# A change to a kernel

A Trainium2 kernel in raw Bass. Each change is traced through the code before it is run; then its result is given, and at the end why.

## The inputs

From the reference program:

~~~python
kernel_name = 'mk_gnn_ffn_d1_gnn_r32_94fe14'
~~~

The reference program's inputs, by name, type and shape:

~~~text
x: float32 [625, 512]
src: int32 [20000]
dst: int32 [20000]
L0_gnn_W: float32 [512, 512]
L0_gnn_b_w: float32 [512]
L0_gnn_a: float32 [1024]
L0_gnn_b_a: float32 []
L0_ffn_Wr: float32 [512, 8]
L0_ffn_br: float32 [8]
L0_ffn_W1: float32 [8, 512, 512]
L0_ffn_b1: float32 [8, 512]
L0_ffn_W2: float32 [8, 512, 512]
L0_ffn_b2: float32 [8, 512]
~~~

## The kernel

This version passes the check below. Parts that the changes do not touch are left out, as marked.

~~~python
from contextlib import ExitStack
import concourse.bass as bass
from concourse import mybir
F32 = mybir.dt.float32
BF16 = mybir.dt.bfloat16
F32R = mybir.dt.float32r
I32 = mybir.dt.int32
U32 = mybir.dt.uint32
ALU = mybir.AluOpType
ACT = mybir.ActivationFunctionType
AX_X = mybir.AxisListType.X
N = 625
D = 512
E = 20000
NE = 8
NB = 5
BP = N // NB
KB = D // 128
EPS = 1e-5
SLOPE = 0.2
MAX_W = 3e38
MIN_DEN = 1e-38
CH = 125
NCH = E // CH
EP = NCH // 2
SW = BP + 1
WC = 114
WINDOWS = [(14, 90)] * 2 + [(6, 106)] * 2 + [(2, 114)] * 8 + [(6, 106)] * 2 + [(14, 90)] * 2
SAME_WINDOW = ((slice(0, 8, 7), 0), (slice(1, 7, 5), 2), (slice(2, 6), 4))
GN = 100
NG = -(-N // GN)
NP = NG * GN
GW = GN * NB
BAT = 10
NBAT = -(-NCH // BAT)
EARLY_AGG = (152,) * NB
BUSY_START = 13
BEFORE_ORDER = 5
EVICT_AT = {3: (0, 1), 9: (2,), 10: (3,), 11: (4,), 12: (5,), 13: (6,)}
SMALL_AFTER = 10
STATS_AT = {1: 2, 2: 3, 4: 4}
W_TURNS = (2, 3, 0, 1)
RB = 8
XW = 112
RING = RB * BAT
OHW = SW + WC
CAP = 128
ROUNDS = -(-N // CAP)
ROW = D + 5
GATE, TOK, MEAN, VAR, RSTD = D, D + 1, D + 2, D + 3, D + 4
HALF = D // 2
BASE_L, SD, SS_HIGH, SS_LOW, LOGIT, ONE = 0, NE, NE + 1, NE + 2, NE + 3, 2 * NE + 3
H0 = ONE + 1
HW0 = H0 + HALF
HXW = HW0 + HALF
AGG0 = NE + 1
NCAT = 3 + NE
FAR = 65536.0
BASE = 4096.0
ROUND = 1.5 * 2.0 ** 23
NO_TOKEN = 1 << 20
SPLIT_FROM = 0
NEAR = 2
WBUF = 4
def window_start(c):
    return c // 32 * (32 * CH * N * NB // E) + c % 32 // 8 * 156 + c % 8 // 2 * 39 + c % 2 * 20 - 48
IDENTITY, BANDS, ONES_B, PADDING, ORDER = range(1, 6)
def gnn_ffn(nc, x, src, dst, w_gnn, b_w, a, b_a, w_r, b_r, w1, b1, w2, b2, out):
    ctx = ExitStack()
    with ctx:
        offset = {}
        def sb(name, shape, dt=F32):
            offset[name] = -(-nc.sbuf_base // 32) * 32
            return ctx.enter_context(nc.sbuf_tensor(name, shape, dt))
        def over(host, skip, name, shape):
            return nc.alloc_sbuf_tensor_at(name, shape, F32R, offset=offset[host] + 4 * skip)
        def sem(name):
            return ctx.enter_context(nc.semaphore(name))
        rows = sb("rows", [BP, NB, ROW])
        xn = sb("xn", [BP, NB, D])
        xnT = sb("xnT", [128, KB, N])
        hx = sb("hx", [BP, NB, HXW])
        wexp_xsT = sb("wexp_xsT", [128, NB * NP])
# ... lines 84 to 96 left out
        bias = wt_fill[0:BP, 2 * 1024 + 128:2 * 1024 + 128 + HXW]
# ... lines 98 to 106 left out
        w1_sb = sb("w1_sb", [128, WBUF, KB, D])
        w2_sb = sb("w2_sb", [128, WBUF, KB, D])
        ring_xs = sb("ring_xs", [128, RING * OHW // 2])
        ring = ring_xs[:, :].bitcast(BF16).rearrange("p (s w) -> p s w", s=RING)
        xs = ring_xs[:, 0:NE * ROW].rearrange("p (e r) -> p e r", e=NE)
        b2_bc = ring_xs[:, NE * ROW:NE * (ROW + D)].rearrange("p (e n) -> p e n", e=NE)
        hot_near = ring_xs[0:BP, NE * (ROW + D):NE * (ROW + D) + NB * NEAR * CAP].rearrange("p (b n) -> p b n", b=NB)
        xs_n, xsT, h1T = (wexp_xsT[:, i * 2 * D:(i + 1) * 2 * D] for i in range(3))
        xs_n = xs_n.rearrange("p (s n) -> p s n", s=2)
        xsT = xsT.rearrange("p (s k n) -> p s k n", s=2, k=KB)
        h1T = h1T.rearrange("p (s k n) -> p s k n", s=2, k=KB)
        w2_hi = [over("xnT", 0, "w2_hi0", [128, KB, D]), over("wg", 0, "w2_hi1", [128, KB, D])]
        h1_hi = over("wt_fill", 0, "h1_hi", [128, 2, KB, CAP])
# ... lines 120 to 138 left out
        lower = sb("lower", [BP, BP], BF16)
        bad = sb("bad", [128, 6])
        bad_limit = sb("bad_limit", [128, 6])
        flags = sb("flags", [1, 2], I32)
        stats = sb("stats", [BP, 2, 6])
        mv = sb("mv", [BP, NB, 2])
        rstd1 = sb("rstd1", [BP, NB])
        vare = sb("vare", [BP, 2, NB])
        std1 = sb("std1", [BP, NB])
        base_l = sb("base_l", [BP, NB, NE])
        minus_half = sb("minus_half", [BP, 1])
        shift1 = sb("shift1", [BP, 2, NB])
        warm = sb("warm", [BP, 1])
# ... lines 152 to 158 left out
        emin = sb("emin", [BP, NB])
        hot = sb("hot", [BP, NB, NE], BF16)
        gate_e = sb("gate_e", [BP, NB, NE])
        gsum = sb("gsum", [BP, NB])
        prod = sb("prod", [BP, NB, NE])
        rank = sb("rank", [BP, NB])
        over = sb("over", [BP, NB])
        under = sb("under", [BP, NB])
        slot_i = sb("slot_i", [BP, NB], I32)
        slot_f = sb("slot_f", [BP, NB])
        novr = sb("novr", [BP, 1])
        xs_dram = nc.dram_tensor("xs_dram", [NE * CAP, ROW], F32, kind="Internal").ap()
        pairs = [ctx.enter_context(nc.psum_tensor(f"pair{i}", [128, 2, 512], F32)) for i in range(4)]
# ... lines 172 to 191 left out
        near_bank = [pb[2], pb[5]]
# ... lines 193 to 223 left out
        var_ready = sem("var_ready")
# ... lines 225 to 252 left out
        x2_ready = sem("x2_ready")
# ... lines 254 to 258 left out
        gates_exp = sem("gates_exp")
# ... lines 260 to 267 left out
        gen_used = sem("gen_used")
        gen_counted = sem("gen_counted")
        gen_wt = sem("gen_wt")
        first_redone = sem("first_redone")
        agg_half = sem("agg_half")
        agg_done = sem("agg_done")
        xn2_ready = sem("xn2_ready")
        hot_near_made = sem("hot_near_made")
        near_placed = [sem(f"near_placed{i}") for i in range(NEAR)]
        over_made = sem("over_made")
        over_summed = sem("over_summed")
        over_flag = sem("over_flag")
        slots_ready = sem("slots_ready")
        slot_f_ready = sem("slot_f_ready")
        rows_scattered = sem("rows_scattered")
# ... lines 283 to 285 left out
        xsT_ready = sem("xsT_ready")
# ... lines 287 to 301 left out
        def rows_of(t, b, w=D):
            return t[b * BP:(b + 1) * BP, 0:w]
        SPLIT = range(SPLIT_FROM, NE)
        HALVES = [(0, 1), (1, 1), (0, 0), (1, 0), (2, 0), (3, 0), (4, 0), (2, 1), (3, 1), (4, 1)]
        def copies(b, t):
            return HALVES.index((b, t)) + 1
        @block.sync
        def _(sp):
            def load_x(b):
                sp.dma_start(rows[0:XW, b, 0:D], x[b * BP:b * BP + XW, :]).then_inc(x_loaded[b], 16)
# ... lines 312 to 328 left out
            def load_weights(r, e):
                n = r * NE + e
                if not (isinstance(n, int) and n < WBUF):
                    sp.wait_ge(l2_done, n - WBUF + 1)
                sp.dma_start(w1_sb[:, e % WBUF, :, :],
                             w1[e].rearrange("(k p) f -> p k f", p=128)).then_inc(w_loaded[e], 16)
                sp.dma_start(w2_sb[:, e % WBUF, :, :],
                             w2[e].rearrange("(k p) f -> p k f", p=128)).then_inc(w_loaded[e], 16)
            def load_slots(r):
                sp.wait_ge(rows_scattered, (r + 1) * (16 * NB))
                for e in (2, 0, 3, 1, *range(4, NE)):
                    sp.dma_start(xs[:, e, :], xs_dram[e * CAP:(e + 1) * CAP, :]).then_inc(xs_loaded[e], 16)
# ... lines 341 to 358 left out
        def _(pool):
            chain = [0]
            def link(ins):
                chain[0] += 1
                ins.then_inc(pool_chain, 1)
                pool.wait_ge(pool_chain, chain[0])
# ... lines 365 to 383 left out
            def inv_std(b):
                pool.wait_ge(var_ready, b + 1)
                nc.gpsimd.tensor_tensor(rstd1[:, b:b + 1], vare[:, 0, b:b + 1], minus_half[:, :], ALU.pow).then_inc(rstd_ready, 1)
            for b in range(3):
                inv_std(b)
            pool.wait_ge(ba_loaded, 16)
            nc.gpsimd.tensor_scalar(ba_part[:, 0:1], ba_bc[:, :], 1.0 - SLOPE, None, ALU.mult)
            nc.gpsimd.tensor_scalar(ba_part[:, 1:2], ba_bc[:, :], SLOPE, None, ALU.mult).then_inc(ba_parts_made, 1)
            for b in range(3, NB):
                inv_std(b)
            nc.gpsimd.memset(zeros_b[:, :], 0.0)
            nc.gpsimd.memset(ones_b[:, :], 1.0).then_inc(consts_made, 1)
            pool.wait_ge(wx_copied, 1)
            nc.gpsimd.memset(wexp[:, :, N:NP], 0.0).then_inc(consts_made, 1)
            pool.wait_ge(br_loaded, 16)
            nc.gpsimd.tensor_scalar(minus_br[:, :], br_bc[:, :], -1.0, None, ALU.mult).then_inc(minus_br_made, 1)
            pool.wait_ge(rstd_ready, NB)
            link(nc.gpsimd.tensor_tensor(std1[:, :], vare[:, 0, :], rstd1[:, :], ALU.mult))
            pool.wait_ge(h_copied, 2 * NB)
            nc.gpsimd.tensor_tensor(base_l[:, :, :], hx[:, :, BASE_L:BASE_L + NE],
                                    std1[:, :].unsqueeze(2).to_broadcast([BP, NB, NE]), ALU.mult).then_inc(base_scaled, 1)
# ... lines 405 to 407 left out
            nc.gpsimd.iota(iota_g[:, :], pattern=[[1, GW]], base=0, channel_multiplier=0,
                           allow_small_or_imprecise_dtypes=True)
            link(nc.gpsimd.memset(lower[:, :], 1.0))
            nc.gpsimd.affine_select(out=lower[:, :], in_=lower[:, :], compare_op=ALU.is_gt, fill=0.0,
                                    base=0, pattern=[[1, BP]], channel_multiplier=-1).then_inc(consts_made, 1)
            def inv_std2(b):
                pool.wait_ge(var_ready, NB + b + 1)
                link(nc.gpsimd.tensor_tensor(rows[:, b, RSTD:RSTD + 1], vare[:, 1, b:b + 1], minus_half[:, :], ALU.pow))
                pool.sem_inc(rstd_ready, 1)
                nc.gpsimd.tensor_scalar(shift1[:, 1, b:b + 1], rows[:, b, MEAN:MEAN + 1], rows[:, b, RSTD:RSTD + 1],
                                        -1.0, ALU.mult, ALU.mult).then_inc(shift_ready, 1)
            slot_bound = pool.to_reg(NE * CAP - 1)
            token_bound = pool.to_reg(N - 1)
            def scatter_rows(r, b):
                pool.wait_ge(slots_ready, r * NB + b + 1)
                pool.sem_inc(pool_gate, 1)
                pool.indirect_dma_start(
                    out=xs_dram, out_offset=bass.IndirectOffsetOnAxis(ap=slot_i[:, b:b + 1].bitcast(U32), axis=0),
                    in_=rows[:, b, :], in_offset=None, bounds_check=slot_bound,
                    oob_is_err=False).then_inc(rows_scattered, 16)
            def scatter_out(r):
                for e in range(NE):
                    pool.wait_ge(y_ready, r * NE + e + 1)
                    pool.sem_inc(pool_gate, 1)
                    pool.indirect_dma_start(
                        out=out, out_offset=bass.IndirectOffsetOnAxis(ap=xs[:, e, TOK:TOK + 1].bitcast(U32), axis=0),
                        in_=xs[:, e, 0:D], in_offset=None, bounds_check=token_bound,
                        oob_is_err=False).then_inc(out_written, 16)
            pool.wait_ge(fill_stored, 16)
            inv_std2(0)
            for b in range(NB):
# ... lines 439 to 441 left out
            scatter_out(0)
            pool.wait_ge(out_written, 16 * NE)
            pool.wait_ge(over_flag, 1)
            more = pool.value_load(flags[0:1, 1:2])
            with pool.If(more != 0):
# ... lines 447 to 453 left out
        def _(act):
# ... lines 455 to 460 left out
            def centre(b):
                act.wait_ge(mean_ready, b + 1)
                nc.scalar.activation(xn[:, b, :], rows[:, b, 0:D], ACT.Identity, bias=mv[:, b, 0:1],
                                     scale=-1.0).then_inc(xn_ready, 1)
            def copy_xnT(b):
                act.wait_ge(xn_turned, b + 1)
                nc.scalar.activation(xnT[:, :, b * BP:(b + 1) * BP],
                                     turn_bank[b % 2][:, 0:KB * BP].rearrange("p (k n) -> p k n", k=KB), ACT.Copy,
                                     scale=-1.0).then_inc(xnT_ready, 1)
            def copy_w_turn(j):
                act.wait_ge(w_turned, j + 1)
                nc.scalar.copy(w_turn[:, W_TURNS[j], :], w_turn_bank[j % 2][:, :]).then_inc(w_turn_copied, 1)
            def fill_bias():
                act.wait_ge(consts_summed, 1)
                act.wait_ge(bias_zeroed, 1)
                act.wait_ge(ba_parts_made, 1)
                for i in range(2):
                    nc.scalar.activation(bias[:, SS_HIGH + i:SS_HIGH + i + 1], const_ps[:, i:i + 1], ACT.Identity,
                                         bias=ba_part[:, i:i + 1])
                nc.scalar.copy(bias[:, LOGIT:LOGIT + NE], const_ps[:, 2:2 + NE]).then_inc(bias_made, 1)
            def copy_wx():
                act.wait_ge(wxT_done, 1)
                nc.scalar.copy(wxT[:, :], wxT_ps).then_inc(wxT_copied, 1)
# ... lines 484 to 513 left out
            for i, (at, q) in enumerate(SAME_WINDOW):
                for t in range(2):
                    rel = key_d[0:CH, 1, :, 0].rearrange("p (g c) -> p g c", g=8)[:, at, :]
                    nc.scalar.activation(outside_k[0:CH, t, :].rearrange("p (g c) -> p g c", g=8)[:, at, :], rel, ACT.Relu,
                                         bias=bad_limit[0:CH, 2 * i + t:2 * i + t + 1], scale=1.0 if t else -1.0,
                                         accum_out=bad[0:CH, 2 * i + t:2 * i + t + 1]).then_inc(bad_made, 1)
            act.wait_ge(consts_made, IDENTITY)
            for k in range(NB):
                act.wait_ge(h_copied, copies(k, 0))
                nc.scalar.activation(diag[:, k, :], ident[0:BP, 0:BP], ACT.Copy,
                                     scale=hx[:, k, SD:SD + 1]).then_inc(diag_ready, 1)
            def exp_leaky(k):
                act.wait_ge(leaky_made, k + 1)
                nc.scalar.activation(wexp[:, k, 0:N], wexp[:, k, 0:N], ACT.Exp,
                                     bias=hx[:, k, SS_LOW:SS_LOW + 1]).then_inc(wexp_ready, 1)
            act.wait_ge(sdst_done, 1)
            nc.scalar.activation(sd_low[:, :], sdst, ACT.Copy, scale=SLOPE).then_inc(sd_ready, 1)
            for k in range(NB):
                exp_leaky(k)
            def high_w2(e):
                act.wait_ge(w_loaded[e], 32)
                if e < 2:
                    act.wait_ge(h_done, 2 * NB)
                else:
                    act.wait_ge(l2_done, e - 1)
                nc.scalar.copy(w2_hi[e % 2][:, :, :], w2_sb[:, e % WBUF, :, :]).then_inc(w2_hi_made, 1)
            high_w2(0)
            high_w2(1)
            def normalise_row(b):
                act.wait_ge(shift_ready, b + 1)
                nc.scalar.activation(xn[:, b, :], rows[:, b, 0:D], ACT.Identity, bias=shift1[:, 1, b:b + 1],
                                     scale=rows[:, b, RSTD:RSTD + 1]).then_inc(xn2_ready, 1)
            def gate(b):
                act.wait_ge(lmin_ready, b + 1)
                nc.scalar.activation(gate_e[:, b, :], lg[:, b, :], ACT.Exp, bias=lmin[:, b:b + 1], scale=-1.0,
                                     accum_out=gsum[:, b:b + 1]).then_inc(gates_exp, 1)
            for b in range(NB):
                normalise_row(b)
                gate(b)
            def round_act(r):
                static = isinstance(r, int)
                def copy_xsT(e):
                    act.wait_ge(xs_turned, r * NE + e + 1)
                    if not (static and e < 2):
                        act.wait_ge(l1_done, r * NE + e - 1)
                    nc.scalar.copy(xsT[:, e % 2, :, :],
                                   xsT_bank[e % 2][:, :].rearrange("p (k n) -> p k n", k=KB)).then_inc(xsT_ready, 1)
                def copy_near(i):
                    act.wait_ge(near_placed[i], 1)
                    nc.scalar.copy(xsT[:, i, :, :],
                                   near_bank[i][:, :].rearrange("p (k n) -> p k n", k=KB)).then_inc(xsT_ready, 1)
                if static:
                    copy_near(0)
                    copy_near(1)
                else:
                    copy_xsT(0)
                for e in range(NE):
                    relu(r, e)
                    if e + 1 < NE and not (static and e + 1 < NEAR):
                        copy_xsT(e + 1)
                    if static and 2 <= e + 1 < NE:
                        high_w2(e + 1)
            def relu(r, e):
                act.wait_ge(l1_half, r * NE + e + 1)
                if not (isinstance(r, int) and e < 2):
                    act.wait_ge(l2_done, r * NE + e - 1)
                for f in range(2):
                    last = nc.scalar.activation(h1T[:, e % 2, f, :], l1_bank[e % 2][0][:, f * CAP:(f + 1) * CAP], ACT.Relu,
                                                bias=b1T[:, e * KB + f:e * KB + f + 1])
                    if isinstance(r, int) and e in SPLIT:
                        last = nc.scalar.activation(h1_hi[:, e % 2, f, :], l1_bank[e % 2][0][:, f * CAP:(f + 1) * CAP],
                                                    ACT.Relu, bias=b1T[:, e * KB + f:e * KB + f + 1])
                last.then_inc(relu_act, 1)
# ... lines 587 to 593 left out
        def _(dve):
            chain = [0]
            def link(ins):
                chain[0] += 1
                ins.then_inc(dve_chain, 1)
                dve.wait_ge(dve_chain, chain[0])
            def make_keys():
                dve.wait_ge(edges_loaded, 2 * 16)
                link(nc.vector.tensor_copy(edge_f[:, :, :, :], edge_i[:, :, :, :]))
                srcf, dstf, hi = edge_f[:, 0, :, :], edge_f[:, 1, :, :], hi_f[:, :, :]
                link(nc.vector.tensor_scalar(hi, srcf, float(BP // 2), 1.0 / BP, ALU.subtract, ALU.mult))
                link(nc.vector.tensor_scalar(hi, hi, ROUND, ROUND, ALU.add, ALU.subtract))
                nc.vector.scalar_tensor_tensor(key_f[:, 0, :, :], hi, -float(BP), srcf, ALU.mult, ALU.add)
                nc.vector.scalar_tensor_tensor(key_f[:, 1, :, :], dstf, float(NB), hi, ALU.mult,
                                               ALU.add).then_inc(keys_made, 1)
            def block_stats(b):
                dve.wait_ge(x_loaded[b], 16)
                link(nc.vector.bn_stats(stats[:, b % 2, :], rows[:, b, 0:D]))
                nc.vector.bn_aggr(mv[:, b, :], stats[:, b % 2, :]).then_inc(mean_ready, 1)
                dve.wait_ge(mean_ready, b + 1)
                nc.vector.tensor_scalar(vare[:, 0, b:b + 1], mv[:, b, 1:2], EPS, None, ALU.add).then_inc(var_ready, 1)
# ... lines 615 to 655 left out
            def weigh(g, ready, ps, done):
                at = bass.ds(g * GN, GN)
                dve.wait_ge(*ready)
                nc.vector.scalar_tensor_tensor(wt[:, :, at], wexp[:, :, at], MAX_W,
                                               ps[0:BP, 0:GW].rearrange("p (n k) -> p k n", k=NB),
                                               ALU.min, ALU.mult).then_inc(done, 1)
            def weigh_band(g):
                weigh(g, (counts_done, g + 1), count_bank[g], wt_done)
            def leaky(k):
                dve.wait_ge(sd_ready, 1)
                nc.vector.scalar_tensor_tensor(wexp[:, k, 0:N], sdst, hx[:, k, SS_HIGH:SS_HIGH + 1], sd_low[:, :],
                                               ALU.add, ALU.max).then_inc(leaky_made, 1)
            def evict_h(i):
                b, t = HALVES[i]
                at = slice(HW0, HXW) if t else slice(0, HW0)
                dve.wait_ge(h_done, i + 1)
                dve.wait_ge(rstd_ready, b + 1)
                if i == 0:
                    dve.wait_ge(bias_loaded, 16)
                elif i == 2:
                    dve.wait_ge(bias_made, 1)
                nc.vector.scalar_tensor_tensor(hx[:, b, at], h_bank[i % 3][0:BP, 0:at.stop - at.start], rstd1[:, b:b + 1],
                                               bias[:, at], ALU.mult, ALU.add).then_inc(h_copied, 1)
# ... lines 679 to 705 left out
            with dve.If(outside != 0):
# ... lines 707 to 710 left out
                with dve.Fori(0, NG) as g:
# ... lines 712 to 716 left out
                    weigh(g, (gen_counted, g + 1), gen_bank, gen_wt)
                    nc.vector.tensor_scalar(keyT[0:CH, 1, :], keyT[0:CH, 1, :], -float(GW), None, ALU.add).then_inc(gen_wt, 1)
                    dve.wait_ge(gen_wt, g * 2 + 3)
                dve.wait_ge(first_redone, NB)
            def invert_den(b):
                link(nc.vector.tensor_scalar(den[:, b % 2, 0:1], agg_pair[b % 2][0:BP, 0, NE:NE + 1], MIN_DEN, None, ALU.max))
                link(nc.vector.reciprocal(den[:, b % 2, 1:2], den[:, b % 2, 0:1]))
            def add_gnn(b):
                pair, rden = agg_pair[b % 2], den[:, b % 2, 1:2]
                if b < NB - 1:
                    dve.wait_ge(agg_done, b + 1)
                    invert_den(b)
                    halves = rows[:, b, 0:D].rearrange("p (t n) -> p t n", t=2)
                    nc.vector.scalar_tensor_tensor(halves, pair[0:BP, :, AGG0:AGG0 + HALF], rden, halves, ALU.mult,
                                                   ALU.add).then_inc(x2_ready, 1)
                    dve.wait_ge(x2_ready, b + 1)
                    link(nc.vector.bn_stats(stats[:, 0, :], rows[:, b, 0:D]))
                    link(nc.vector.bn_aggr(rows[:, b, MEAN:MEAN + 2], stats[:, 0, :]))
                else:
                    dve.wait_ge(agg_half, 1)
                    invert_den(b)
                    for t in range(2):
                        if t:
                            dve.wait_ge(agg_done, NB)
                        half = rows[:, b, t * HALF:(t + 1) * HALF]
                        ins = nc.vector.scalar_tensor_tensor(half, pair[0:BP, t, AGG0:AGG0 + HALF], rden, half, ALU.mult, ALU.add)
                        if t:
                            ins.then_inc(x2_ready, 1)
                            dve.wait_ge(x2_ready, NB)
                        else:
                            link(ins)
                        link(nc.vector.bn_stats(stats[:, t, :], half))
                    link(nc.vector.bn_aggr(rows[:, b, MEAN:MEAN + 2], stats[:, :, :].rearrange("p s c -> p (s c)")))
                nc.vector.tensor_scalar(vare[:, 1, b:b + 1], rows[:, b, VAR:VAR + 1], EPS, None, ALU.add).then_inc(var_ready, 1)
                nc.vector.scalar_tensor_tensor(raw[:, b, :], pair[0:BP, 0, 0:NE], rden, base_l[:, b, :], ALU.mult,
                                               ALU.add).then_inc(raw_ready, 1)
            def choose(b):
                dve.wait_ge(raw_ready, b + 1)
                dve.wait_ge(rstd_ready, NB + b + 1)
                link(nc.vector.scalar_tensor_tensor(lg[:, b, :], raw[:, b, :], rows[:, b, RSTD:RSTD + 1], minus_br[:, :],
                                                    ALU.mult, ALU.add))
                nc.vector.tensor_reduce(lmin[:, b:b + 1], lg[:, b, :], AX_X, ALU.min).then_inc(lmin_ready, 1)
                dve.wait_ge(lmin_ready, b + 1)
                link(nc.vector.scalar_tensor_tensor(cand[:, b, :], lg[:, b, :], lmin[:, b:b + 1], first_slot[:, :],
                                                    ALU.is_equal, ALU.mult))
                link(nc.vector.tensor_reduce(emin[:, b:b + 1], cand[:, b, :], AX_X, ALU.min))
                nc.vector.tensor_scalar(hot[:, b, :], cand[:, b, :], emin[:, b:b + 1], None,
                                        ALU.is_equal).then_inc(hot_ready, 1)
            def place_near(b):
                dve.wait_ge(slot_f_ready, b + 1)
                nc.vector.tensor_scalar(hot_near[:, b, :], iota_g[0:BP, 0:NEAR * CAP], slot_f[:, b:b + 1], None,
                                        ALU.is_equal).then_inc(hot_near_made, 1)
            def find_slot(b):
                dve.wait_ge(gates_exp, b + 1)
                nc.vector.reciprocal(rows[:, b, GATE:GATE + 1], gsum[:, b:b + 1])
                dve.wait_ge(hot_ready, b + 1)
                dve.wait_ge(ranks_done, b + 1)
                link(nc.vector.tensor_tensor_reduce(out=prod[:, b, :], in0=rank_bank[0:BP, b * NE:(b + 1) * NE],
                                                    in1=hot[:, b, :], scale=1.0, scalar=BASE, op0=ALU.mult, op1=ALU.add,
                                                    accum_out=rank[:, b:b + 1]))
                link(nc.vector.tensor_scalar(over[:, b:b + 1], rank[:, b:b + 1], BASE + CAP, FAR, ALU.is_ge, ALU.mult))
                nc.vector.scalar_tensor_tensor(slot_i[:, b:b + 1], rank[:, b:b + 1], emin[:, b:b + 1], over[:, b:b + 1],
                                               ALU.add, ALU.add).then_inc(slots_ready, 1)
                nc.vector.scalar_tensor_tensor(slot_f[:, b:b + 1], rank[:, b:b + 1], emin[:, b:b + 1], over[:, b:b + 1],
                                               ALU.add, ALU.add).then_inc(slot_f_ready, 1)
            def split_w2(e):
                dve.wait_ge(w2_hi_made, e + 1)
                nc.vector.tensor_tensor(w2_lo[:, e % WBUF, :, :], w2_sb[:, e % WBUF, :, :],
                                        w2_hi[e % 2][:, :, :].bitcast(F32), ALU.subtract).then_inc(w2_split, 1)
            dve.wait_ge(consts_made, ORDER)
            dve.wait_ge(minus_br_made, 1)
            dve.wait_ge(base_scaled, 1)
            for b in range(NB):
                add_gnn(b)
                if b >= 1:
                    find_slot(b - 1)
                    place_near(b - 1)
                choose(b)
            find_slot(NB - 1)
            place_near(NB - 1)
            nc.vector.tensor_reduce(novr[:, :], over[:, :], AX_X, ALU.add).then_inc(over_made, 1)
            dve.wait_ge(over_summed, 1)
            nc.vector.tensor_copy(flags[0:1, 1:2], over_sum).then_inc(over_flag, 1)
            def round_dve(r, step):
                static = isinstance(r, int)
                def n(e):
                    return r * NE + e + 1
                def normalise(e):
                    scale_x(e)
                    add_b2(e)
                def scale_x(e):
                    dve.wait_ge(xs_loaded[e], r * 16 + 16)
                    if not (static and e < 2):
                        dve.wait_ge(xs_turned, n(e) - 2)
                    nc.vector.tensor_scalar(xs_n[:, e % 2, :], xs[:, e, 0:D], xs[:, e, MEAN:MEAN + 1],
                                            xs[:, e, RSTD:RSTD + 1], ALU.subtract, ALU.mult).then_inc(xs_n_ready, 1)
                def add_b2(e):
                    dve.wait_ge(xs_loaded[e], r * 16 + 16)
                    dve.wait_ge(xs_n_ready, n(e))
                    nc.vector.scalar_tensor_tensor(xs[:, e, 0:D], b2_bc[:, e, :], xs[:, e, GATE:GATE + 1],
                                                   xs[:, e, 0:D], ALU.mult, ALU.add).then_inc(step, 1)
                def relu(e):
                    dve.wait_ge(l1_done, n(e))
# ... lines 820 to 828 left out
                    if static and e in SPLIT:
                        dve.wait_ge(relu_act, n(e))
                        dve.wait_ge(relu_dve, n(e))
                        nc.vector.tensor_tensor(h1_lo[:, e % 2, :, :], h1T[:, e % 2, :, :],
                                                h1_hi[:, e % 2, :, :].bitcast(F32), ALU.subtract).then_inc(h1_split, 1)
                def finish(e):
                    dve.wait_ge(l2_done, n(e))
                    dve.wait_ge(step, n(e))
                    nc.vector.scalar_tensor_tensor(xs[:, e, 0:D], l2_bank[e % 2][:, :], xs[:, e, GATE:GATE + 1],
                                                   xs[:, e, 0:D], ALU.mult, ALU.add).then_inc(y_ready, 1)
                if static:
                    dve.sem_inc(xs_n_ready, NEAR)
                    split_w2(0)
                else:
                    normalise(0)
                    normalise(1)
                for e in range(NE):
                    relu(e)
                    if static and e == 0:
# ... lines 848 to 865 left out
            with dve.If(more != 0):
                with dve.Fori(1, ROUNDS) as r:
                    dve.wait_ge(rows_scattered, r * (16 * NB))
                    nc.vector.tensor_scalar(rank[:, :], rank[:, :], -float(CAP), None, ALU.add).then_inc(round_chain, 1)
                    dve.wait_ge(round_chain, r * 4 - 3)
                    nc.vector.tensor_scalar(over[:, :], rank[:, :], BASE + CAP, FAR, ALU.is_ge, ALU.mult).then_inc(round_chain, 1)
                    nc.vector.scalar_tensor_tensor(under[:, :], rank[:, :], BASE, emin[:, :], ALU.is_lt,
                                                   ALU.mult).then_inc(round_chain, 1)
# ... lines 874 to 882 left out
        def _(pe):
            def keep_busy(n, bank):
                for _ in range(n):
                    nc.tensor.matmul(bank[:, 0:128], ones_f[:, :], ones_f[:, :], start=True, stop=True,
                                     skip_group_check=True)
# ... lines 888 to 890 left out
            def turn_keys():
                pe.wait_ge(keys_made, 1)
                for s in range(2):
                    for h in range(2):
                        at = s * NCH + h * EP
                        last = nc.tensor.transpose(key_bank[0:CH, at:at + EP], key_f[:, s, h, :], ident[0:EP, 0:EP])
                last.then_inc(keys_turned, 1)
            def turn_x(b):
                pe.wait_ge(xn_ready, b + 1)
                if b >= 2:
                    pe.wait_ge(xnT_ready, b - 1)
                for k in range(KB):
                    last = nc.tensor.transpose(turn_bank[b % 2][:, k * BP:(k + 1) * BP], xn[:, b, k * 128:(k + 1) * 128],
                                               ident[0:BP, 0:BP])
                last.then_inc(xn_turned, 1)
            def turn_columns():
                pe.wait_ge(cols_loaded, 2 * 16)
                nc.tensor.transpose(cols_ps, col_rows[:, :], ident[0:3 * KB, 0:3 * KB]).then_inc(cols_turned, 1)
            def turn_wr():
                pe.wait_ge(wr_loaded, 16)
                for e in range(NE):
                    last = nc.tensor.transpose(wrT_ps[:, e * KB:(e + 1) * KB],
                                               wr_rows[:, :].rearrange("k (p e) -> k e p", e=NE)[:, e, :], ident[0:KB, 0:KB])
                last.then_inc(wr_turned, 1)
            def sum_wr():
                pe.wait_ge(wr_copied, 1)
                for k in range(KB):
                    last = nc.tensor.matmul(wr_ps, ones_f[:, :], wr_sb[:, k, :], start=(k == 0), stop=(k == KB - 1),
                                            skip_group_check=True)
                last.then_inc(wr_summed, 1)
            def turn_b1():
                pe.wait_ge(b1_loaded, 16)
                pe.wait_ge(w_turn_copied, KB)
                nc.tensor.transpose(b1_ps, b1_rows[:, :], ident[0:NE * KB, 0:NE * KB]).then_inc(b1_turned, 1)
            def turn_w(j):
                if j >= 2:
                    pe.wait_ge(w_turn_copied, j - 1)
                elif j == 0:
                    pe.wait_ge(cols_copied, 1)
                at = W_TURNS[j]
                pe.wait_ge(wg_loaded[at // 2], 16)
                for k in range(KB):
                    last = nc.tensor.transpose(w_turn_bank[j % 2][:, k * 128:(k + 1) * 128],
                                               wg[:, k, H0 + at * 128:H0 + (at + 1) * 128], ident[:, :])
                last.then_inc(w_turned, 1)
            def times_columns():
                pe.wait_ge(w_turn_copied, KB)
                pe.wait_ge(cat_made, 1)
                pe.wait_ge(wr_centred, 1)
                pe.wait_ge(keys_copied, 1)
                for j in range(KB):
                    last = nc.tensor.matmul(wxT_ps, cat[:, j, :], w_turn[:, j, :], start=(j == 0), stop=(j == KB - 1))
                last.then_inc(wxT_done, 1)
            def turn_wx():
                pe.wait_ge(wxT_copied, 1)
                pe.wait_ge(bias_made, 1)
                for k in range(KB):
                    last = nc.tensor.transpose(wx_ps[:, k * NCAT:(k + 1) * NCAT], wxT[:, k * 128:(k + 1) * 128],
                                               ident[0:NCAT, 0:NCAT])
                last.then_inc(wx_done, 1)
            def sum_consts():
                pe.wait_ge(cat_b_made, 1)
                pe.wait_ge(w_turn_copied, KB - 1)
                for j in range(KB):
                    last = nc.tensor.matmul(const_ps, ones_f[:, 0:BP], cat_b[:, j, :], start=(j == 0),
                                            stop=(j == KB - 1), skip_group_check=True)
                last.then_inc(consts_summed, 1)
# ... lines 958 to 972 left out
            def test_windows():
                pe.wait_ge(bad_made, 6)
                pe.wait_ge(b1_copied, 1)
                for t in range(6):
                    last = nc.tensor.matmul(bad_sum, ones_f[0:CH, 0:1], bad[0:CH, t:t + 1], start=(t == 0), stop=(t == 5),
                                            skip_group_check=True)
                last.then_inc(bad_summed, 1)
            def repeat_sdst():
                for k in range(NB):
                    pe.wait_ge(diag_ready, k + 1)
                    for c0, c1 in ((k * BP, min((k + 1) * BP, 512)), (512, (k + 1) * BP)):
                        if c0 < c1:
                            last = nc.tensor.matmul(sdst[:, c0:c1], ones_f[0:BP, 0:BP], diag[:, k, c0 - k * BP:c1 - k * BP],
                                                    start=True, stop=True)
                last.then_inc(sdst_done, 1)
            def opens_bank(g):
                if g == 0:
                    pe.wait_ge(wr_centred, 1)
                elif g == 1:
                    pe.wait_ge(wxT_copied, 1)
                elif g == 2:
                    pe.wait_ge(bad_flag, 1)
                elif g < NG - 1:
                    pe.wait_ge(h_copied, len(HALVES))
                elif g == NG - 1:
                    pe.wait_ge(wt_done, 1)
# ... lines 999 to 1034 left out
            def multiply_half(b, k, t):
                to = agg_pair[b % 2][0:BP, 0, 0:AGG0 + HALF] if t == 0 else agg_pair[b % 2][0:BP, 1, AGG0:AGG0 + HALF]
                at = slice(LOGIT, HW0) if t == 0 else slice(HW0, HXW)
                return nc.tensor.matmul(to, wt[:, k, b * BP:(b + 1) * BP], hx[:, k, at], start=(k == 0), stop=(k == NB - 1))
            def multiply(b, k):
                multiply_half(b, k, 0)
                return multiply_half(b, k, 1)
            def count_batch(q):
                for c in range(q * BAT, min((q + 1) * BAT, NCH)):
                    count(c)
                    for i, at in enumerate(EARLY_AGG):
                        if at == c:
                            aggregate(i // NB, i % NB)
# ... lines 1048 to 1088 left out
            with pe.If(outside != 0):
                pe.wait_ge(wt_done, NG)
                with pe.Fori(0, NG) as g:
# ... lines 1092 to 1094 left out
                    with pe.Fori(0, NCH) as c:
                        pe.wait_ge(gen_made, g * NCH + c + 1)
                        nc.tensor.matmul(gen_bank[0:SW, 0:GW], gen_a[0:CH, :], gen_b[0:CH, :], start=False, stop=False,
                                         skip_group_check=True).then_inc(gen_used, 1)
                    nc.tensor.matmul(gen_bank[:, :], zeros_b[:, 0:128], zeros_b[:, :], start=False, stop=True,
                                     skip_group_check=True).then_inc(gen_counted, 1)
                pe.wait_ge(gen_wt, NG * 2 + 1)
                for k in range(NB):
                    multiply(0, k).then_inc(first_redone, 1)
            def order(b):
                pe.wait_ge(hot_ready, b + 1)
                if b >= 1:
                    pe.wait_ge(slots_ready, b)
                to = rank_bank[0:BP, b * NE:(b + 1) * NE]
                for t in range(b):
                    nc.tensor.matmul(to, ones_b[0:BP, 0:BP], hot[:, t, :], start=(t == 0), stop=False)
                nc.tensor.matmul(to, lower[:, :], hot[:, b, :], start=(b == 0), stop=True).then_inc(ranks_done, 1)
            pe.wait_ge(consts_made, ORDER)
            for b in range(NB - 1):
# ... lines 1114 to 1121 left out
            for t in range(2):
                for k in range(NB):
                    if (t, k) == (0, 2):
                        order(NB - 3)
                    last = multiply_half(NB - 1, k, t)
                last.then_inc(agg_half if t == 0 else agg_done, 1)
            order(NB - 2)
            def place(b, i):
                pe.wait_ge(hot_near_made, b + 1)
                pe.wait_ge(xn2_ready, b + 1)
                for k in range(KB):
                    last = nc.tensor.matmul(near_bank[i][:, k * CAP:(k + 1) * CAP], xn[:, b, k * 128:(k + 1) * 128],
                                            hot_near[:, b, i * CAP:(i + 1) * CAP], start=(b == 0 and k == 0),
                                            stop=(b == NB - 1), skip_group_check=True)
                if b == NB - 1:
                    last.then_inc(near_placed[i], 1)
            for b, i in [(b, i) for b in range(NB - 1) for i in range(NEAR)]:
                if (b, i) == (BEFORE_ORDER // NEAR, BEFORE_ORDER % NEAR):
                    order(NB - 1)
                place(b, i)
            for i in range(NEAR):
                place(NB - 1, i)
            pe.wait_ge(over_made, 1)
            nc.tensor.matmul(over_sum, novr[:, :], ones_f[0:BP, 0:1], start=True, stop=True).then_inc(over_summed, 1)
            def round_pe(r):
                static = isinstance(r, int)
                def n(e):
                    return r * NE + e + 1
                def turn(e):
                    pe.wait_ge(xs_n_ready, n(e))
                    if not (static and e < 2):
                        pe.wait_ge(xsT_ready, n(e) - 2)
                    for k in range(KB):
                        last = nc.tensor.transpose(xsT_bank[e % 2][:, k * CAP:(k + 1) * CAP],
                                                   xs_n[:, e % 2, k * 128:(k + 1) * 128], ident[:, :])
                    last.then_inc(xs_turned, 1)
                def layer1(e):
                    pe.wait_ge(xsT_ready, n(e))
                    pe.wait_ge(w_loaded[e], r * 32 + 32)
                    if not (static and e < 2):
                        pe.wait_ge(relu_act, n(e) - 2)
                        pe.wait_ge(relu_dve, n(e) - 2)
                    for f in range(KB):
                        to = l1_bank[e % 2][f // 2][:, (f % 2) * CAP:(f % 2 + 1) * CAP]
                        for k in range(KB):
                            last = nc.tensor.matmul(to,
                                                    w1_sb[:, e % WBUF, k, f * 128:(f + 1) * 128], xsT[:, e % 2, k, :],
                                                    start=(k == 0), stop=(k == KB - 1))
                        if f == 1:
                            last.then_inc(l1_half, 1)
                    last.then_inc(l1_done, 1)
                def layer2(e, between=None):
                    pe.wait_ge(relu_act, n(e))
                    pe.wait_ge(relu_dve, n(e))
# ... lines 1176 to 1213 left out
_INS = ['x', 'src', 'dst', 'L0_gnn_W', 'L0_gnn_b_w', 'L0_gnn_a', 'L0_gnn_b_a', 'L0_ffn_Wr', 'L0_ffn_br', 'L0_ffn_W1',
        'L0_ffn_b1', 'L0_ffn_W2', 'L0_ffn_b2']
def kernel(**inputs):
# ... lines 1217 to 1222 left out
    for name in _INS:
# ... lines 1224 to 1227 left out
        args.append(nc.dram_tensor(f"in_{name}_dram", a.shape, _mybir.dt.from_np(a.dtype), kind="ExternalInput").ap())
    args.append(nc.dram_tensor("out_0_dram", (N, D), _mybir.dt.float32, kind="ExternalOutput").ap())
# ... lines 1230 to 1233 left out
~~~

## The check

Each version is built for the chip and then run in the instruction-level simulator with its race detector on. The run must end, and the outputs must be finite and agree with the reference within bounds. A version can fail by a data race, a semaphore race, a deadlock, NaN or inf, wrong values, a read of memory that it has not written, or a refusal by the build. The simulator fills memory that was never written with NaN and refuses most reads of bytes that still belong to an earlier tile. The race detector takes semaphore waits and drains, with what follows from them, as order. Queue order serves between TensorE's matmuls and transposes, except in the row-tile case below; on another engine it does not order a compute instruction's write after an earlier compute instruction's read, whatever the distance. It also counts as data races, when nothing orders them, two engines on one PSUM bank and 32-partition quadrant, reads included; two matmuls from different row tiles of one tiling mode into one bank and quadrant; and two Pool instructions in which different Q7 cores both read or both write the same 16 partitions, the cores being counted from each operand's start partition. A wait on an engine's compute instruction covers its earlier compute instructions. Most reads of SBUF or PSUM bytes last written under another tensor's name are refused, padding included.

## Change 1, to the kernel above

~~~diff
--- before.py
+++ after.py
@@ -35,7 +35,6 @@
 NBAT = -(-NCH // BAT)
 EARLY_AGG = (152,) * NB
 BUSY_START = 13
-BEFORE_ORDER = 5
 EVICT_AT = {3: (0, 1), 9: (2,), 10: (3,), 11: (4,), 12: (5,), 13: (6,)}
 SMALL_AFTER = 10
 STATS_AT = {1: 2, 2: 3, 4: 4}
@@ -110,7 +109,9 @@
         ring = ring_xs[:, :].bitcast(BF16).rearrange("p (s w) -> p s w", s=RING)
         xs = ring_xs[:, 0:NE * ROW].rearrange("p (e r) -> p e r", e=NE)
         b2_bc = ring_xs[:, NE * ROW:NE * (ROW + D)].rearrange("p (e n) -> p e n", e=NE)
-        hot_near = ring_xs[0:BP, NE * (ROW + D):NE * (ROW + D) + NB * NEAR * CAP].rearrange("p (b n) -> p b n", b=NB)
+        hot_near = over("ring_xs", NE * (ROW + D), "hot_near", [BP, NB, NEAR * CAP])
+        xn_hi = over("wexp_xsT", 0, "xn_hi", [BP, NB, D])
+        xn_lo = over("xn", 0, "xn_lo", [BP, NB, D])
         xs_n, xsT, h1T = (wexp_xsT[:, i * 2 * D:(i + 1) * 2 * D] for i in range(3))
         xs_n = xs_n.rearrange("p (s n) -> p s n", s=2)
         xsT = xsT.rearrange("p (s k n) -> p s k n", s=2, k=KB)
@@ -142,6 +143,7 @@
         flags = sb("flags", [1, 2], I32)
         stats = sb("stats", [BP, 2, 6])
         mv = sb("mv", [BP, NB, 2])
+        sums = sb("sums", [BP, 2, NB])
         rstd1 = sb("rstd1", [BP, NB])
         vare = sb("vare", [BP, 2, NB])
         std1 = sb("std1", [BP, NB])
@@ -271,9 +273,13 @@
         first_redone = sem("first_redone")
         agg_half = sem("agg_half")
         agg_done = sem("agg_done")
+        mean2_ready = sem("mean2_ready")
+        squares2_ready = sem("squares2_ready")
         xn2_ready = sem("xn2_ready")
+        xn_hi_ready = sem("xn_hi_ready")
+        xn_lo_ready = sem("xn_lo_ready")
         hot_near_made = sem("hot_near_made")
-        near_placed = [sem(f"near_placed{i}") for i in range(NEAR)]
+        near_placed = [sem(f"near_placed{i}") for i in range(2)]
         over_made = sem("over_made")
         over_summed = sem("over_summed")
         over_flag = sem("over_flag")
@@ -411,7 +417,11 @@
             nc.gpsimd.affine_select(out=lower[:, :], in_=lower[:, :], compare_op=ALU.is_gt, fill=0.0,
                                     base=0, pattern=[[1, BP]], channel_multiplier=-1).then_inc(consts_made, 1)
             def inv_std2(b):
-                pool.wait_ge(var_ready, NB + b + 1)
+                if b < NB - 1:
+                    pool.wait_ge(squares2_ready, b + 1)
+                    link(nc.gpsimd.tensor_scalar(vare[:, 1, b:b + 1], sums[:, 1, b:b + 1], 1.0 / D, EPS, ALU.mult, ALU.add))
+                else:
+                    pool.wait_ge(var_ready, NB + 1)
                 link(nc.gpsimd.tensor_tensor(rows[:, b, RSTD:RSTD + 1], vare[:, 1, b:b + 1], minus_half[:, :], ALU.pow))
                 pool.sem_inc(rstd_ready, 1)
                 nc.gpsimd.tensor_scalar(shift1[:, 1, b:b + 1], rows[:, b, MEAN:MEAN + 1], rows[:, b, RSTD:RSTD + 1],
@@ -539,6 +549,13 @@
                 nc.scalar.copy(w2_hi[e % 2][:, :, :], w2_sb[:, e % WBUF, :, :]).then_inc(w2_hi_made, 1)
             high_w2(0)
             high_w2(1)
+            def squares_of_row(b):
+                act.wait_ge(mean2_ready, b + 1)
+                nc.scalar.activation(xn[:, b, :], rows[:, b, 0:D], ACT.Square, bias=rows[:, b, MEAN:MEAN + 1], scale=-1.0,
+                                     accum_out=sums[:, 1, b:b + 1]).then_inc(squares2_ready, 1)
+            def high_row(b):
+                act.wait_ge(xn2_ready, b + 1)
+                nc.scalar.copy(xn_hi[:, b, :], xn[:, b, :]).then_inc(xn_hi_ready, 1)
             def normalise_row(b):
                 act.wait_ge(shift_ready, b + 1)
                 nc.scalar.activation(xn[:, b, :], rows[:, b, 0:D], ACT.Identity, bias=shift1[:, 1, b:b + 1],
@@ -548,7 +565,10 @@
                 nc.scalar.activation(gate_e[:, b, :], lg[:, b, :], ACT.Exp, bias=lmin[:, b:b + 1], scale=-1.0,
                                      accum_out=gsum[:, b:b + 1]).then_inc(gates_exp, 1)
             for b in range(NB):
+                if b < NB - 1:
+                    squares_of_row(b)
                 normalise_row(b)
+                high_row(b)
                 gate(b)
             def round_act(r):
                 static = isinstance(r, int)
@@ -558,13 +578,12 @@
                         act.wait_ge(l1_done, r * NE + e - 1)
                     nc.scalar.copy(xsT[:, e % 2, :, :],
                                    xsT_bank[e % 2][:, :].rearrange("p (k n) -> p k n", k=KB)).then_inc(xsT_ready, 1)
-                def copy_near(i):
-                    act.wait_ge(near_placed[i], 1)
-                    nc.scalar.copy(xsT[:, i, :, :],
-                                   near_bank[i][:, :].rearrange("p (k n) -> p k n", k=KB)).then_inc(xsT_ready, 1)
+                def copy_near():
+                    act.wait_ge(near_placed[0], 1)
+                    nc.scalar.copy(xsT[:, :, 0:2, :], near_bank[0][:, :].rearrange("p (k s n) -> p s k n", k=2, s=2)).then_inc(
+                        xsT_ready, 1)
                 if static:
-                    copy_near(0)
-                    copy_near(1)
+                    copy_near()
                 else:
                     copy_xsT(0)
                 for e in range(NE):
@@ -728,10 +747,10 @@
                     invert_den(b)
                     halves = rows[:, b, 0:D].rearrange("p (t n) -> p t n", t=2)
                     nc.vector.scalar_tensor_tensor(halves, pair[0:BP, :, AGG0:AGG0 + HALF], rden, halves, ALU.mult,
-                                                   ALU.add).then_inc(x2_ready, 1)
+                                                   ALU.add, accum_out=sums[:, 0, b:b + 1]).then_inc(x2_ready, 1)
                     dve.wait_ge(x2_ready, b + 1)
-                    link(nc.vector.bn_stats(stats[:, 0, :], rows[:, b, 0:D]))
-                    link(nc.vector.bn_aggr(rows[:, b, MEAN:MEAN + 2], stats[:, 0, :]))
+                    nc.vector.tensor_scalar(rows[:, b, MEAN:MEAN + 1], sums[:, 0, b:b + 1], 1.0 / D, None,
+                                            ALU.mult).then_inc(mean2_ready, 1)
                 else:
                     dve.wait_ge(agg_half, 1)
                     invert_den(b)
@@ -747,7 +766,8 @@
                             link(ins)
                         link(nc.vector.bn_stats(stats[:, t, :], half))
                     link(nc.vector.bn_aggr(rows[:, b, MEAN:MEAN + 2], stats[:, :, :].rearrange("p s c -> p (s c)")))
-                nc.vector.tensor_scalar(vare[:, 1, b:b + 1], rows[:, b, VAR:VAR + 1], EPS, None, ALU.add).then_inc(var_ready, 1)
+                    nc.vector.tensor_scalar(vare[:, 1, b:b + 1], rows[:, b, VAR:VAR + 1], EPS, None,
+                                            ALU.add).then_inc(var_ready, 1)
                 nc.vector.scalar_tensor_tensor(raw[:, b, :], pair[0:BP, 0, 0:NE], rden, base_l[:, b, :], ALU.mult,
                                                ALU.add).then_inc(raw_ready, 1)
             def choose(b):
@@ -766,19 +786,23 @@
                 dve.wait_ge(slot_f_ready, b + 1)
                 nc.vector.tensor_scalar(hot_near[:, b, :], iota_g[0:BP, 0:NEAR * CAP], slot_f[:, b:b + 1], None,
                                         ALU.is_equal).then_inc(hot_near_made, 1)
+            def low_row(b):
+                dve.wait_ge(xn_hi_ready, b + 1)
+                nc.vector.tensor_tensor(xn_lo[:, b, :], xn[:, b, :], xn_hi[:, b, :].bitcast(F32),
+                                        ALU.subtract).then_inc(xn_lo_ready, 1)
             def find_slot(b):
-                dve.wait_ge(gates_exp, b + 1)
-                nc.vector.reciprocal(rows[:, b, GATE:GATE + 1], gsum[:, b:b + 1])
                 dve.wait_ge(hot_ready, b + 1)
                 dve.wait_ge(ranks_done, b + 1)
                 link(nc.vector.tensor_tensor_reduce(out=prod[:, b, :], in0=rank_bank[0:BP, b * NE:(b + 1) * NE],
                                                     in1=hot[:, b, :], scale=1.0, scalar=BASE, op0=ALU.mult, op1=ALU.add,
                                                     accum_out=rank[:, b:b + 1]))
                 link(nc.vector.tensor_scalar(over[:, b:b + 1], rank[:, b:b + 1], BASE + CAP, FAR, ALU.is_ge, ALU.mult))
+                nc.vector.scalar_tensor_tensor(slot_f[:, b:b + 1], rank[:, b:b + 1], emin[:, b:b + 1], over[:, b:b + 1],
+                                               ALU.add, ALU.add).then_inc(slot_f_ready, 1)
+                dve.wait_ge(gates_exp, b + 1)
+                nc.vector.reciprocal(rows[:, b, GATE:GATE + 1], gsum[:, b:b + 1])
                 nc.vector.scalar_tensor_tensor(slot_i[:, b:b + 1], rank[:, b:b + 1], emin[:, b:b + 1], over[:, b:b + 1],
                                                ALU.add, ALU.add).then_inc(slots_ready, 1)
-                nc.vector.scalar_tensor_tensor(slot_f[:, b:b + 1], rank[:, b:b + 1], emin[:, b:b + 1], over[:, b:b + 1],
-                                               ALU.add, ALU.add).then_inc(slot_f_ready, 1)
             def split_w2(e):
                 dve.wait_ge(w2_hi_made, e + 1)
                 nc.vector.tensor_tensor(w2_lo[:, e % WBUF, :, :], w2_sb[:, e % WBUF, :, :],
@@ -787,11 +811,14 @@
             dve.wait_ge(minus_br_made, 1)
             dve.wait_ge(base_scaled, 1)
             for b in range(NB):
+                if b >= 1:
+                    low_row(b - 1)
                 add_gnn(b)
                 if b >= 1:
                     find_slot(b - 1)
                     place_near(b - 1)
                 choose(b)
+            low_row(NB - 1)
             find_slot(NB - 1)
             place_near(NB - 1)
             nc.vector.tensor_reduce(novr[:, :], over[:, :], AX_X, ALU.add).then_inc(over_made, 1)
@@ -838,6 +865,9 @@
                                                    xs[:, e, 0:D], ALU.mult, ALU.add).then_inc(y_ready, 1)
                 if static:
                     dve.sem_inc(xs_n_ready, NEAR)
+                    dve.wait_ge(near_placed[1], 1)
+                    nc.vector.tensor_copy(xsT[:, :, 2:4, :],
+                                          near_bank[1][:, :].rearrange("p (k s n) -> p s k n", k=2, s=2)).then_inc(xsT_ready, 1)
                     split_w2(0)
                 else:
                     normalise(0)
@@ -1126,21 +1156,21 @@
                     last = multiply_half(NB - 1, k, t)
                 last.then_inc(agg_half if t == 0 else agg_done, 1)
             order(NB - 2)
-            def place(b, i):
+            def place(b):
                 pe.wait_ge(hot_near_made, b + 1)
-                pe.wait_ge(xn2_ready, b + 1)
+                pe.wait_ge(xn_lo_ready, b + 1)
                 for k in range(KB):
-                    last = nc.tensor.matmul(near_bank[i][:, k * CAP:(k + 1) * CAP], xn[:, b, k * 128:(k + 1) * 128],
-                                            hot_near[:, b, i * CAP:(i + 1) * CAP], start=(b == 0 and k == 0),
+                    to = near_bank[k // 2][:, k % 2 * NEAR * CAP:(k % 2 + 1) * NEAR * CAP]
+                    nc.tensor.matmul(to, xn_hi[:, b, k * 128:(k + 1) * 128], hot_near[:, b, :], start=(b == 0 and k % 2 == 0),
+                                     stop=False, skip_group_check=True)
+                    last = nc.tensor.matmul(to, xn_lo[:, b, k * 128:(k + 1) * 128], hot_near[:, b, :], start=False,
                                             stop=(b == NB - 1), skip_group_check=True)
-                if b == NB - 1:
-                    last.then_inc(near_placed[i], 1)
-            for b, i in [(b, i) for b in range(NB - 1) for i in range(NEAR)]:
-                if (b, i) == (BEFORE_ORDER // NEAR, BEFORE_ORDER % NEAR):
-                    order(NB - 1)
-                place(b, i)
-            for i in range(NEAR):
-                place(NB - 1, i)
+                    if b == NB - 1 and k % 2 == 1:
+                        last.then_inc(near_placed[k // 2], 1)
+            for b in range(NB - 1):
+                place(b)
+            order(NB - 1)
+            place(NB - 1)
             pe.wait_ge(over_made, 1)
             nc.tensor.matmul(over_sum, novr[:, :], ones_f[0:BP, 0:1], start=True, stop=True).then_inc(over_summed, 1)
             def round_pe(r):
@@ -1156,7 +1186,7 @@
                                                    xs_n[:, e % 2, k * 128:(k + 1) * 128], ident[:, :])
                     last.then_inc(xs_turned, 1)
                 def layer1(e):
-                    pe.wait_ge(xsT_ready, n(e))
+                    pe.wait_ge(xsT_ready, max(n(e), NEAR) if static else n(e))
                     pe.wait_ge(w_loaded[e], r * 32 + 32)
                     if not (static and e < 2):
                         pe.wait_ge(relu_act, n(e) - 2)
~~~

### Trace

1. Hunks in order.
 - `BEFORE_ORDER` is removed.
 - `hot_near`, `xn_hi` and `xn_lo` become F32R tensors placed over `ring_xs`, `wexp_xsT` and `xn`.
 - `sums` is added, [BP,2,NB].
 - Four semaphores are added. `near_placed` keeps two entries.
 - `inv_std2` takes the variance of rows 0..3 from `sums[:, 1]`, and that of row 4 at `var_ready` NB+1.
 - Act gains `squares_of_row` and `high_row`. `copy_near` becomes one copy of bank 0.
 - `add_gnn` drops `bn_stats`/`bn_aggr` for b<4 and writes only MEAN. The VAR addition moves into the b=4 branch.
 - `low_row` is added, and `find_slot` is reordered.
 - DVE copies near bank 1.
 - `place` handles both chunks with hi/lo matmuls, and `order(NB-1)` moves.
 - `layer1` waits for `xsT_ready` of at least 2.

2. Placement. `ring_xs` holds 80*240/2 = 9600 floats. `hot_near` begins at 8*1029 = 8232 and ends at 9512; byte skip 32928 is 1029*32. `wexp_xsT` holds 5*700 = 3500 floats and `xn_hi` takes 2560. `xn_lo` covers `xn` exactly. The function `over` is rebound by `over = sb("over", ...)` only further down. All fit.

3. Does `xn_hi` overwrite live `wexp`? DVE reads `wexp` in `weigh`, before the `add_gnn` loop. `high_row(0)` follows Act's wait on `mean2_ready`, incremented by DVE after every `weigh`, the redo path included. That wait closes it.

4. Does later data overwrite `xn_hi` too soon? `xs_n` is floats 0..1023 (rows 0, 1), `xsT` 1024..2047 (rows 2, 3), `h1T` from 2048 (row 4). Act writes `xsT[:, :, 0:2]` after `near_placed[0]`, sent at b=4, k=1, when place(2) and place(3) have finished; the Trainium skill's page on TensorE states that matmuls start and complete in program order. PE still reads row 4 then, disjoint from `xsT`. DVE waits `near_placed[1]` before its copy and before `xs_n` is written. `h1T` is written after `l1_half`, which follows all of `place`.

5. The `xn` chain for row 0. Squares go to `xn` and raise `squares2_ready`; Pool computes `vare`, linked, then RSTD, linked, then `shift_ready`; Act writes `xn` again, `xn2_ready` 1; `high_row` waits it; `low_row` waits `xn_hi_ready` 1 and subtracts in place; PE waits `xn_lo_ready` 1. WAW and WAR are each covered. Matmul operands `xn_hi`, `xn_lo` and `hot_near` are all F32R and written under those names.

6. Arithmetic. The accumulator of the sum gives MEAN = sum/512. Square(mean - x) accumulated over 512, times 1/512 plus EPS, is the biased variance. `x2_ready` is waited before `sums` is read. Hi plus lo keeps nearly all the fp32 bits, and the one-hot is 0 or 1. Values hold.

7. PSUM flags. Bank 0 receives k=0 in columns 0..255 with start at b=0, which clears the bank's bits. k=1 in columns 256..511 has no start, so hi overwrites and lo adds. Bank 1 does the same with k=2 and 3. This matches the skill's PSUM page, where `first_mm` clears the bank's bits over the quadrants written. The copies view "(k s n)" as [p, s, k, n] into `xsT[:, :, 0:2]` and `xsT[:, :, 2:4]`: chunk s, block k is right.

8. Bank conflict? Act reads near bank 0 while PE writes k=2, 3 to near bank 1: `pb[2]` against `pb[5]`. The first `place` still follows `order(NB-2)`, with its wait on `slots_ready` 3. DVE reads bank 1 after `near_placed[1]`, and layer1(0) cannot start before both copies.

9. Could `xsT_ready` be met by different increments? Act and DVE each add 1 without mutual order, and layer1(0) and layer1(1) wait 2, needing both. turn(2) waits 1. It also waits `xs_n_ready` 3, from scale_x(2), which on DVE comes after the printed `relu(0)` wait on `l1_done` 1; so layer1(0) and its wait of 2 precede turn(2). copy_xsT(2) waits `l1_done` 1 likewise. This closes.

10. Deadlock? DVE trip 1: low_row(0) needs high_row(0), then shift 1, then squares 1, then mean2 1, all from trip 0. Gate(0) needs lmin 1, from choose(0). choose(1) needs rstd NB+2, then squares(1), after gate(0). In trip 4, find_slot(3) needs order(3), issued before place(0). place(3) needs place_near(3) in trip 4; order(4) needs choose(4) and slots 4; low_row(4) needs `var_ready` 6, incremented by add_gnn(4): 5+1. find_slot(4) then needs order(4), whose predecessors are met. The Pool lines between `inv_std2` and the scatter are left out; either order of the two works. No cycle.

11. `find_slot`: `slot_f` now precedes the reciprocal; rank and `over` are linked. GATE is written before `slot_i` raises `slots_ready`, so the scatter sees it.

12. Who writes each column of `rows` read by a DMA? `scatter_rows` has `in_=rows[:, b, :]`, all 517 columns. 0:D comes from x and add_gnn, GATE from the reciprocal, MEAN from the new `tensor_scalar`, RSTD from Pool, TOK from an unprinted line. VAR, column 515, had one printed writer: `bn_aggr(rows[:, b, MEAN:MEAN + 2], ...)`. For b = 0..3 it is removed, and the replacement writes `MEAN:MEAN + 1` only. The x load stops at D. For b=4 `bn_aggr` remains.

13. Is that column used? The scatter puts it into `xs_dram`, and `xs[:, e, :]` loads it back. `scale_x` uses MEAN and RSTD, the rest GATE and TOK; no printed compute line reads VAR of `xs`. So values would survive, yet the DMA itself reads 4 bytes per partition that no printed line writes. An unseen initialisation could cover it, though the old code had no need of one. First met at scatter_rows(0, 0), on every schedule.

14. Weighing. Orders, aliases, flags and counts close. The remaining fault is the unwritten VAR column in rows 0..3 read by the scatter, certain on every schedule unless a left-out line fills it or the simulator lets a DMA carry unwritten bytes. The forecast is a read of never-written memory, with real doubt.

Verdict before the run: it reads memory that it has not written, or goes out of bounds (chance of passing: 44 in 100).

### Result

The version read memory that it had not written, or went out of bounds.

~~~text
RuntimeError: Attempt to read data for sbuf tensor rows (id: 6) accessed memory that's partially uninitialized
~~~

## Trying a fix

Steps 12 and 13 found it: the "partially uninitialized" sbuf tensor `rows` is what `scatter_rows` reads whole, with column 515 (`VAR`) unwritten for blocks 0 to 3. The repair must define those columns before the first scatter; Pool, the issuer, can do so early.

~~~diff
--- before.py
+++ after.py
@@ -414,4 +414,5 @@
             nc.gpsimd.iota(iota_g[:, :], pattern=[[1, GW]], base=0, channel_multiplier=0,
                            allow_small_or_imprecise_dtypes=True)
+            nc.gpsimd.memset(rows[:, 0:NB - 1, VAR:VAR + 1], 0.0)
             link(nc.gpsimd.memset(lower[:, :], 1.0))
             nc.gpsimd.affine_select(out=lower[:, :], in_=lower[:, :], compare_op=ALU.is_gt, fill=0.0,
~~~

Pool's `link` on the `lower` memset waits for completion and covers the new memset before it, so every scatter follows the write. No count changes, and block 4 stays with `bn_aggr`. The zeros are carried but never used in printed arithmetic. The remaining risk is a fault hidden behind the first: a left-out wait on `var_ready`, which now gets fewer increments, or the two writers' `xsT_ready` increments. A pass is more likely than not. Chance of passing: 74 in 100.

The patched version passed the check.

The pass confirms that column `VAR` of blocks 0 to 3 was the unwritten part and that neither feared hidden fault appears under this check. It settles nothing about the chip. The patch cures the refused read by really writing the bytes, adds no wait and keeps the change. "must define those columns" is too narrow: a scatter that leaves out `VAR` would avoid this read too, but the load of whole rows from `xs_dram` would then need another writer for that column, and no printed line is one. The `var_ready` risk was a guess at left-out lines.

## Why change 1 failed

The rule is the check's own: a version can fail by a read of bytes never written. The message names `rows`, and with the patched version's pass it shows that a DMA that only copies such bytes counts. Before the change `bn_aggr(rows[:, b, MEAN:MEAN + 2], ...)` protected the scatter by filling the column.

By the printed code only the checker objects: after the scatter nothing printed reads VAR of `xs`. A chip would carry stale bytes to `xs_dram` and back without effect (not run).

The trace in hindsight. Step 12 decided it, and it holds. The message with the patched version's pass settles both doubts of step 14: no left-out line fills the column, and the simulator does not let a DMA carry unwritten bytes. Step 9 placed scale_x(2) after `relu(0)` and step 10 accepted "either order of the two works" for the Pool loop, both over left-out lines. The patched version keeps the orders that the code has, so its pass supports those; it does not test the other Pool order.

To carry over. When a change narrows or redirects a write into a packed row, list the columns that a later whole-row DMA reads and find a writer for each, including columns that no computation uses afterwards.
